# A change to a kernel

A Trainium2 kernel in raw Bass. Each change is traced through the code before it is run; then its result is given, and at the end why.

## The kernel

This version passes the check below. Parts that the changes do not touch are left out, as marked.

~~~python
from contextlib import ExitStack
import concourse.bass as bass
from concourse import mybir
F32 = mybir.dt.float32
F32R = mybir.dt.float32r
BF16 = mybir.dt.bfloat16
I16 = mybir.dt.int16
I32 = mybir.dt.int32
ALU = mybir.AluOpType
ACT = mybir.ActivationFunctionType
AX = mybir.AxisListType
def gps_kernel(nc, x, src, dst, gnn_w, gnn_rows, a_prelu, norm_w, w_qkv, mem_k, mem_v, w_out, b_out,
               out_norm_w, pos_t, scales, value_w, out_wt, out_b, out):
    NODES, D = x.shape
    TP = 125
    T = NODES // TP
# ... lines 17 to 20 left out
    K = D // 128
# ... lines 22 to 27 left out
    J = HEADS // 2
    NMEM = mem_v.shape[0]
    LAYERS = len(gnn_rows)
    EXPERTS = value_w.shape[0]
    U = 4
# ... lines 33 to 35 left out
    ROOT_D = float(D) ** 0.5
    Q_SCALE = float(C) ** -0.5
    stage_k, stage_v, stage_q, stage_o = range(4)
    def stage_r(l):
# ... lines 40 to 45 stand in the diff
    stage_src = {
        stage_k: w_qkv[:, D:2 * D].rearrange(kp, k=K),
        stage_v: w_qkv[:, 2 * D:3 * D].rearrange(kp, k=K),
        stage_q: w_qkv[:, 0:D].rearrange(kp, k=K),
# ... lines 50 to 63 left out
    BW = 512
    JOBS, BANK = [], []
    def take(names, banks):
        for n, name in enumerate(names):
            JOBS.append(name)
# ... lines 69 to 82 stand in the diff
        graph_jobs += [("hT", l, 0), ("hT", l, 1), ("zR", l, 0), ("zR", l, 1), ("hT", l, 2), ("zR", l, 2),
                       ("hT", l, 3), ("hT", l, 4), ("zR", l, 3), ("zR", l, 4)]
    graph_jobs += [("x2T", i) for i in range(T)] + [("d", 1)]
    take(graph_jobs, (6, 7))
    NJ = len(JOBS)
    JOB = {name: n for n, name in enumerate(JOBS)}
    def after(*name):
        return JOB[name] + 1
    SPLIT = [n for n in JOBS if n[0] in ("xrT", "v", "kN", "qT", "oTa", "oTb", "hT", "x2T")]
    def hi_after(*name):
        return SPLIT.index(name) + 1
    SUMS = [((0,), slice(0, SA)), ((1,), slice(0, SA)), ((0, 1), slice(SA, TT)),
            ((2,), slice(0, SA)), ((3,), slice(0, SA)), ((2, 3), slice(SA, TT))]
    LAYER_STEPS = [("add", 0), ("stats", 0), ("add", 1), ("stats", 1), ("norm", 0), ("add", 2), ("stats", 2),
# ... lines 97 to 111 stand in the diff
        def sb(name, shape, dt=F32, stack=ctx):
            return stack.enter_context(nc.sbuf_tensor(name, shape, dt))
        def sem(name):
            return ctx.enter_context(nc.semaphore(name))
        ident = sb("ident", [128, 128])
        ones = sb("ones", [128, 128])
# ... lines 118 to 134 left out
        flag = sb("flag", [1, 1], I32)
        work = sb("work", [128, OHR * 2 * T * OHW], BF16)
        onehot = work[:, :].rearrange("p (u s n) -> p u s n", u=OHR, s=2)
        workf = work[:, :].bitcast(F32)
        def scratch(n):
# ... lines 140 to 145 stand in the diff
        xm_t = sb("xm", [128, T * BW])
        xm = xm_t[0:TP, :].rearrange("p (t n) -> p t n", t=T)
        k_exp = xm_t[:, 0:J * TT].rearrange("p (j n) -> p j n", j=J)
        R = [[sb(f"r{n}_{part}", [128, T * BW], F32R) for part in ("hi", "lo")] for n in range(3)]
# ... lines 150 to 160 left out
        pos_hl = [a[:, 0:K * EXPERTS].rearrange("p (k n) -> p k n", k=K) for a in R[2]]
        split_w = [[sb(f"w{n}_{part}", [128, K, D], F32R) for part in ("hi", "lo")] for n in range(2)]
        layer_rows = sb("layer_rows", [TP, 2, 3, D])
        b_out_row = sb("b_out_row", [TP, D])
# ... lines 165 to 167 left out
        p2_row = sb("p2_row", [TP, EXPERTS])
# ... lines 169 to 175 left out
        pos = sb("pos", [128, K, EXPERTS])
# ... lines 177 to 182 left out
        mo_norm = sb("mo_norm", [TP, 3, T])
# ... lines 184 to 189 left out
        x2_sq = sb("x2_sq", [TP, T])
        a_max = sb("a_max", [TP, T])
        a_sum = sb("a_sum", [TP, T])
        raw = [sb(f"raw{n}", [128, K, D]) for n in range(2)]
        graph = ExitStack()
# ... lines 195 to 200 stand in the diff
        def bank(*name):
            return bank_at(BANK[JOB[name]])
        def transposed(b):
            return b[:, 0:K * TW].rearrange("p (k n) -> p k n", k=K)
        def count_psum(b):
            first = (4 + 2 * (b % 2)) * BW
# ... lines 207 to 213 left out
        expert_bank = bank_at
        dots_bank = bank_at(T)
# ... lines 216 to 226 left out
        x_again = sem("x_again")
# ... lines 228 to 230 left out
        pos_loaded = sem("pos_loaded")
        raw_loaded = [sem(f"raw_loaded{n}") for n in range(U)]
        stage_hi = sem("stage_hi")
        stage_split = sem("stage_split")
# ... lines 235 to 247 left out
        expert_split = sem("expert_split")
# ... lines 249 to 255 left out
        mo_scaled = sem("mo_scaled")
# ... lines 257 to 265 left out
        bank_full = sem("bank_full")
        bank_free = sem("bank_free")
# ... lines 268 to 275 left out
        h_ready = sem("h_ready")
# ... lines 277 to 279 left out
        pos_sq_ready = sem("pos_sq_ready")
        xm_ready = sem("xm_ready")
# ... lines 282 to 289 stand in the diff
        tile_full = sem("tile_full")
        tile_free = sem("tile_free")
# ... lines 292 to 301 left out
        def _(sp):
            def load_stage(s):
                n = s - PRE
                if 2 <= s < PRE + 2:
# ... lines 306 to 315 stand in the diff
            sp.dma_start(edges_i[:, 0, :], src.rearrange("(c p) -> c p", p=TP)).then_inc(edges_loaded, 16)
            sp.dma_start(edges_i[:, 1, :], dst.rearrange("(c p) -> c p", p=TP)).then_inc(edges_loaded, 16)
            sp.dma_start(h[:, :, :], x.rearrange("(t p) n -> p t n", p=TP)).then_inc(x_loaded, 16)
            load_stage(0)
            load_stage(1)
            sp.dma_start(nw_col[:, :], norm_w.rearrange("(p k) -> p k", k=K)).then_inc(mem_loaded, 16)
            sp.dma_start(memk[:, :, :], mem_k.rearrange("(j p) m -> p j m", p=128)).then_inc(mem_loaded, 16)
            sp.dma_start(memv[:, :], mem_v).then_inc(mem_loaded, 16)
            def row(dest, source, done):
                sp.dma_start(dest, source.partition_broadcast(TP)).then_inc(done, 16)
# ... lines 326 to 329 left out
            sp.dma_start(a_col[:, :], a_prelu.partition_broadcast(128)).then_inc(rows_loaded, 16)
# ... lines 331 to 333 left out
            sp.dma_start(pos[:, :, :], pos_t.rearrange(kp, k=K)).then_inc(pos_loaded, 16)
# ... lines 335 to 337 left out
            sp.wait_ge(bank_full, after("qT", T - 1))
            sp.dma_start(xm, x.rearrange("(t p) n -> p t n", p=TP)).then_inc(x_again, 16)
            for s in range(5, 8):
                load_stage(s)
            for l in range(2, LAYERS):
                sp.wait_ge(h_ready, T * (l - 1))
                for n, source in enumerate(gnn_rows[l]):
                    row(layer_rows[:, l % 2, n, :], source, layer_rows_loaded[l % 2])
            for s in range(8, PRE + 2 * U):
# ... lines 347 to 353 stand in the diff
            load_stage(stage_out)
            for i in range(T):
                sp.wait_ge(out_ready, i + 1)
                sp.dma_start(out[i * TP:(i + 1) * TP, :], xm[:, i, :]).then_inc(stored, 16)
            sp.wait_ge(stored, 16 * T)
        @block.gpsimd
        def _(pool):
            steps = [0]
            def link(ins):
                steps[0] += 1
                ins.then_inc(pool_step, 1)
                pool.wait_ge(pool_step, steps[0])
# ... lines 366 to 379 left out
            pool.memset(ones[:, :], 1.0).then_inc(const_ready, 1)
# ... lines 381 to 384 left out
            def split_stage(s):
                pool.wait_ge(stage_hi, s + 1)
                hi, lo = split_w[s % 2]
                pool.tensor_tensor(lo[:, :, :], raw[raw_slot(s)][:, :, :], hi[:, :, :].bitcast(F32),
                                   ALU.subtract).then_inc(stage_split, 1)
            def h_lo(l, i):
                pool.wait_ge(h_hi_ready, T * l + i + 1)
                pool.tensor_tensor(h_r[1][:, i, :], h[:, i, :], h_r[0][:, i, :].bitcast(F32), ALU.subtract)\
                    .then_inc(h_split, 1)
            def h_bias(l, i):
                pool.wait_ge(bank_full, after("hT", l, i))
# ... lines 396 to 403 left out
            for s in (stage_k, stage_v, stage_q):
                split_stage(s)
            q_scale(0)
            q_scale(1)
            split_stage(stage_o)
# ... lines 409 to 436 stand in the diff
            def link(ins):
                steps[0] += 1
                ins.then_inc(act_step, 1)
                act.wait_ge(act_step, steps[0])
            def wait_stage_used(s):
                if s < PRE:
                    last = {stage_k: ("kTb", J - 1), stage_v: ("v", T - 1), stage_q: ("q", T - 1),
                            stage_o: ("mo", T - 1)}
                    last |= {stage_r(l): ("zR", l, T - 1) for l in range(LAYERS)}
                    if s in last:
                        act.wait_ge(bank_full, after(*last[s]))
                    else:
                        act.wait_ge(layer_full, T * ((s - 5) // 2 + 1))
                else:
                    act.wait_ge(tile_full, T * (s - PRE + 1))
            def split_stage(s):
                act.wait_ge(raw_loaded[raw_slot(s)], 16 * raw_loads(s))
                if s >= 2:
                    wait_stage_used(s - 2)
                act.activation(split_w[s % 2][0][:, :, :], raw[raw_slot(s)][:, :, :], ACT.Copy)\
                   .then_inc(stage_hi, 1)
            def ln_std_of(n):
                act.wait_ge(var_ready, n + 1)
                act.activation(ln_std[:, n:n + 1], mean_var[:, n, 1:2], ACT.Sqrt, bias=ln_eps[:, :])\
                   .then_inc(std_ready, 1)
            def hi_of(job, dest, source):
                act.wait_ge(bank_full, after(*job))
                act.activation(dest, source, ACT.Copy).then_inc(hi_ready, 1)
            def hi_of_tile(job, i, dest):
                hi_of(job, dest[0][:, :, i * TW:i * TW + TP], transposed(bank(*job))[:, :, 0:TP])
            def h_hi(l, i):
                if l == 0:
                    act.wait_ge(xn_ready, i + 1)
                else:
                    act.wait_ge(h_ready, T * (l - 1) + i + 1)
                act.activation(h_r[0][:, i, :], h[:, i, :], ACT.Copy).then_inc(h_hi_ready, 1)
            def adj_hi_of(b):
                act.wait_ge(counted, b + 1)
                act.activation(adj[0][:, :, b * TW:(b + 1) * TW], count_psum(b)[:, :, 0:TW], ACT.Copy)\
                   .then_inc(adj_hi, 1)
# ... lines 477 to 484 left out
            def xr_hi(i):
                act.wait_ge(bank_full, after("xrT", i))
                for k in range(K):
                    ins = act.activation(xr_c[0][:, k, i * TW:i * TW + TP], transposed(bank("xrT", i))[:, k, 0:TP],
                                         ACT.Copy, scale=nw_col[:, k:k + 1])
                ins.then_inc(hi_ready, 1)
# ... lines 491 to 497 stand in the diff
            link(ins)
            act.activation(xr_norm[:, 1, :], xr_norm[:, 0, :], ACT.Sqrt).then_inc(xr_norm_ready, 1)
# ... lines 500 to 505 stand in the diff
                xr_hi(i)
            split_stage(stage_k)
            adj_hi_of(1)
            xr_hi(T - 1)
            split_stage(stage_v)
# ... lines 511 to 523 left out
            def q_exp(i):
                act.wait_ge(bank_free, after("q", i))
                act.activation(xm[:, i, :], xm[:, i, :], ACT.Exp).then_inc(q_exp_ready, 1)
            q_exp(0)
            q_exp(1)
            act.wait_ge(bank_free, after("ctx", 0))
            act.activation(ctx_hl[0][:, :, :], ctx_f, ACT.Copy).then_inc(ctx_hi_ready, 1)
# ... lines 531 to 535 left out
            for j in range(J):
                hi_of(("oTa", j), o_c[0][:, j, 0:SA], bank("oTa", j)[:, 0:SA])
                hi_of(("oTb", j), o_c[0][:, j, SA:TT], bank("oTb", j)[:, 0:SB])
            split_stage(stage_r(0))
            for i in range(T):
# ... lines 541 to 566 stand in the diff
                                       accum_out=x2_sq[:, i:i + 1]).then_inc(x2_sq_ready, 1)
                    elif step == "hT":
# ... lines 569 to 597 stand in the diff
                act.activation(acc_c[0][:, :, i * TW:i * TW + TP], transposed(tail_bank("aT", i))[:, :, 0:TP],
                               ACT.Copy).then_inc(tail_hi, 1)
        @block.vector
        def _(dve):
            steps = [0]
            def link(ins):
                steps[0] += 1
                ins.then_inc(dve_step, 1)
                dve.wait_ge(dve_step, steps[0])
            def minus_hi(dest, source, hi):
                return dve.tensor_tensor(dest, source, hi.bitcast(F32), ALU.subtract)
            def split_expert(n):
                s = PRE + n
                dve.wait_ge(stage_hi, s + 1)
                minus_hi(split_w[s % 2][1][:, :, :], raw[raw_slot(s)][:, :, :], split_w[s % 2][0][:, :, :])\
                    .then_inc(expert_split, 1)
            def lo_of(job, pair, source, at):
                dve.wait_ge(hi_ready, hi_after(*job))
                minus_hi(at(pair[1]), source, at(pair[0])).then_inc(bank_free, 1)
# ... lines 617 to 624 left out
            def ln_stats(n, source):
                link(dve.bn_stats(bn6[:, n, :], source))
                dve.bn_aggr(mean_var[:, n, :], bn6[:, n, :]).then_inc(var_ready, 1)
            def ln_rstd_of(n, last=None):
                last = n if last is None else last
                dve.wait_ge(std_ready, last + 1)
# ... lines 631 to 646 left out
            dve.tensor_scalar(cand[:, 0, :], block_no[:, 0, :], extent[:, 0:1], group_no[:, 0:1],
                              ALU.is_le, ALU.mult).then_inc(cand_ready, 1)
            dve.tensor_scalar(cand[:, 1, :], block_no[:, 1, :], extent[:, 1:2], group_no[:, 1:2],
                              ALU.is_gt, ALU.mult).then_inc(cand_ready, 1)
            dve.wait_ge(edges_loaded, 32)
            dve.tensor_copy(edges_f[:, :, :], edges_i[:, :, :]).then_inc(edges_cast, 1)
            dve.wait_ge(bank_full, after("range", 0))
            dve.tensor_reduce(cand_max[:, :], bank("range", 0)[0:2 * T, 0:EG], AX.X, ALU.max).then_inc(bank_free, 1)
            dve.wait_ge(bank_full, after("edgeT", 0))
            dve.tensor_copy(edge[:, :, :], bank("edgeT", 0)[0:TP, 0:2 * EC].rearrange("p (s c) -> p s c", s=2))\
               .then_inc(bank_free, 1)
            dve.wait_ge(bank_full, after("range", 1))
# ... lines 659 to 662 left out
            dve.tensor_copy(bounds[:, :, :], bounds_f[:, :, :]).then_inc(bank_free, 1)
            dve.wait_ge(bank_free, after("range", 1))
# ... lines 665 to 668 left out
            def onehot_loop(b):
                with dve.Fori(*group_range[b]) as g:
                    so_far = dve.snap(built)
                    for u in range(OHR):
                        dve.wait_ge(slots_free, so_far + (u + 1))
                        onehots(g * OHR + u, u, b)
                    dve.reg_add(built, built, OHR)
            def adj_lo_of(b):
                dve.wait_ge(adj_hi, b + 1)
                at = slice(b * TW, (b + 1) * TW)
                minus_hi(adj[1][:, :, at], count_psum(b)[:, :, 0:TW], adj[0][:, :, at]).then_inc(adj_split, 1)
            def k_max_of(j):
                for n, (name, width) in enumerate((("kTa", SA), ("kTb", SB))):
                    dve.wait_ge(bank_full, after(name, j))
# ... lines 683 to 685 left out
                link(dve.tensor_reduce(k_max[:, j, 2:3], memk[:, j, :], AX.X, ALU.max))
                dve.tensor_reduce(k_neg[:, j:j + 1], k_max[:, j, :], AX.X, ALU.max, negate=True)\
                   .then_inc(k_max_ready, 1)
            def k_sum_of(j):
                dve.wait_ge(k_exp_ready, j + 1)
# ... lines 691 to 706 stand in the diff
                for k in range(K):
                    at = slice(i * TW, i * TW + TP)
                    ins = dve.scalar_tensor_tensor(out=xr_c[1][:, k, at], in0=transposed(bank("xrT", i))[:, k, 0:TP],
                                                   scalar=nw_col[:, k:k + 1], in1=xr_c[0][:, k, at].bitcast(F32),
                                                   op0=ALU.mult, op1=ALU.subtract)
                ins.then_inc(bank_free, 1)
# ... lines 713 to 719 left out
            onehot_loop(4)
            adj_lo_of(3)
            k_sum_of(1)
            k_max_of(2)
            adj_lo_of(4)
# ... lines 725 to 730 stand in the diff
            dve.wait_ge(bank_full, after("cnt", 0))
            in_degree = bank("cnt", 0)[0:TP, 0:2 * T].rearrange("p (t n) -> p t n", n=2)[:, :, 0:1]
            dve.tensor_reduce(cnt_max[:, :], in_degree, AX.XY, ALU.max).then_inc(cnt_max_ready, 1)
            link(dve.tensor_scalar(rcnt[:, :].unsqueeze(2), in_degree, 1.0, None, ALU.max))
            dve.reciprocal(rcnt[:, :], rcnt[:, :]).then_inc(bank_free, 1)
            dve.wait_ge(bank_full, after("flag", 0))
# ... lines 737 to 742 stand in the diff
            dve.tensor_copy(memk_n[:, :], bank("kM", 0)[0:NMEM, :]).then_inc(bank_free, 1)
            def per_head(a):
                return a.rearrange("p (h c) -> p h c", c=C)
            def q_shift(i):
                dve.wait_ge(bank_full, after("q", i))
                link(dve.tensor_reduce(q_max[:, i, :], per_head(bank("q", i)[0:TP, :]), AX.X, ALU.max))
                dve.tensor_tensor(per_head(xm[:, i, :]), per_head(bank("q", i)[0:TP, :]),
                                  q_max[:, i, :].unsqueeze(2).to_broadcast([TP, HEADS, C]), ALU.subtract)\
                   .then_inc(bank_free, 1)
            def q_softmax(i):
# ... lines 753 to 755 left out
                dve.tensor_scalar(q_sum[:, i, :], q_sum[:, i, :], Q_SCALE, None, ALU.mult).then_inc(q_sum_ready, 1)
            q_shift(0)
            q_shift(1)
            dve.wait_ge(bank_full, after("ctx", 0))
            ctx_psum = bank("ctx", 0).rearrange("p (j e) -> p j e", j=J)
            for half in range(2):
                at = slice(C * half, C * half + C)
                ins = dve.tensor_tensor(ctx_f[at, :, at], ctx_psum[at, :, at],
# ... lines 764 to 766 left out
            ins.then_inc(bank_free, 1)
# ... lines 768 to 778 left out
                lo_of_tile(("qT", i), i, q_c)
            for j in range(J):
# ... lines 781 to 802 stand in the diff
                    dve.wait_ge(h_split, i + 1)
                    rest = layer_rows[:, 0, 0, :]
# ... lines 805 to 807 left out
                dve.tensor_tensor(h[:, i, :], bank("zR", l, i)[0:TP, :], rest, ALU.add).then_inc(bank_free, 1)
# ... lines 809 to 811 left out
            for l in range(LAYERS):
                last = l == LAYERS - 1
# ... lines 814 to 820 left out
                for step, i in LAST_STEPS if last else LAYER_STEPS:
                    if step == "add":
                        dve.wait_ge(layer_full, T * l + i + 1)
                        dve.wait_ge(bank_free, after("zR", l, i))
                        dve.scalar_tensor_tensor(out=h[:, i, :], in0=layer_bank(i)[0:TP, :],
                                                 scalar=rcnt[:, i:i + 1], in1=h[:, i, :],
                                                 op0=ALU.mult, op1=ALU.add).then_inc(layer_free, 1)
# ... lines 828 to 830 left out
                    elif step == "norm":
                        n = ln_index(1 + l, i)
                        tmp = scratch(0)[0:TP, :]
                        dve.wait_ge(var_ready, n + 1)
                        dve.scalar_tensor_tensor(out=h[:, i, :], in0=h[:, i, :], scalar=mean_var[:, n, 0:1],
                                                 in1=gain_row, op0=ALU.subtract, op1=ALU.mult)
                        ln_rstd_of(n)
                        link(dve.scalar_tensor_tensor(out=h[:, i, :], in0=h[:, i, :], scalar=ln_rstd[:, n:n + 1],
                                                      in1=shift_row, op0=ALU.mult, op1=ALU.add))
# ... lines 840 to 850 stand in the diff
                        ln_rstd_of(n)
                        ln_apply(n, h[:, i, :], xm[:, i, :]).then_inc(x2n_ready, 1)
                    elif step == "hT":
                        lo_of_tile(("hT", l + 1, i), i, h_c)
                    elif step == "zR":
# ... lines 856 to 875 stand in the diff
            link(dve.tensor_tensor(attn_t[:, :, :], attn_t[:, :, :],
                                   scales_row[:, :].unsqueeze(1).to_broadcast([TP, T, EXPERTS]), ALU.mult))
            for t in range(T):
                dve.tensor_reduce(a_max[:, t:t + 1], attn_t[:, t, :], AX.X, ALU.max, negate=True)\
                   .then_inc(logits_ready, 1)
            dve.wait_ge(exps_ready, T)
            link(dve.reciprocal(a_sum[:, :], a_sum[:, :]))
            for t in range(T):
# ... lines 884 to 891 stand in the diff
                    dve.wait_ge(tile_full, before + (t + 1))
                    dve.wait_ge(tile_free, before + (t + 1 - T))
# ... lines 894 to 900 stand in the diff
            with dve.Fori(1, EXPERTS // U - 1) as i:
                for u in range(U):
                    gather(i * (U * T) + u * T, i * U + u)
                    m = u + 2
                    dve.wait_ge(stage_hi, i * U + (PRE + m + 1))
                    minus_hi(split_w[u % 2][1][:, :, :], raw[m % U][:, :, :], split_w[u % 2][0][:, :, :])\
                        .then_inc(expert_split, 1)
# ... lines 908 to 924 left out
        def _(pe):
            def start_job(name):
                n = JOB[name]
                last = [m for m in range(n) if BANK[m] == BANK[n]]
                if last:
                    pe.wait_ge(bank_free, last[-1] + 1)
                return bank(*name)
# ... lines 932 to 945 left out
            def transposes(job, source):
# ... lines 947 to 949 left out
                ins.then_inc(bank_full, 1)
            pe.wait_ge(const_ready, 1)
            pe.wait_ge(cand_ready, 2)
            pe.transpose(start_job(("range", 0))[0:2 * T, 0:EG], cand[:, :, :].rearrange("p s b -> p (s b)"),
                         ident[0:EG, 0:EG]).then_inc(bank_full, 1)
# ... lines 955 to 958 left out
            ins.then_inc(bank_full, 1)
            pe.wait_ge(bank_free, after("range", 0))
# ... lines 961 to 992 left out
            def k_job(j):
                for name, at in (("kTa", slice(0, SA)), ("kTb", slice(SA, TT))):
# ... lines 995 to 999 left out
                    ins.then_inc(bank_full, 1)
            def project(job, i, s, lhs):
                ins = tile_product(start_job(job)[0:TP, :], lhs, i, weights(s))
                ins.then_inc(bank_full, 1)
# ... lines 1004 to 1011 left out
            pe.wait_ge(stage_split, stage_k + 1)
            pe.wait_ge(bank_free, after("xrT", T - 1))
# ... lines 1014 to 1020 left out
            pe.wait_ge(stage_split, stage_v + 1)
# ... lines 1022 to 1028 left out
                        ins = pe.matmul(b[0:TP, 2 * t:2 * t + 2], adj[part][:, i, t * TW:t * TW + TP], ones_r[:, :],
                                        start=i == 0 and part == 0, stop=i == T - 1 and part == 1)
# ... lines 1031 to 1036 stand in the diff
                for j in range(J):
                    ins = pe.transpose(b[0:TP, 128 * j:128 * j + 128], k_exp[:, j, i * TW:i * TW + TP], ident[:, :])
                ins.then_inc(bank_full, 1)
# ... lines 1040 to 1042 left out
            ins.then_inc(bank_full, 1)
            pe.wait_ge(stage_split, stage_q + 1)
            for i in range(2):
                project(("q", i), i, stage_q, xr_c)
            pe.wait_ge(bank_free, after("kM", 0))
# ... lines 1048 to 1054 left out
            ins.then_inc(bank_full, 1)
            for i in range(2, T):
                project(("q", i), i, stage_q, xr_c)
            for i in range(T):
# ... lines 1059 to 1065 left out
                ins.then_inc(bank_full, 1)
            pe.wait_ge(bank_free, after("qT", T - 1))
            for j in range(J):
                for name, at in (("oTa", slice(0, SA)), ("oTb", slice(SA, TT))):
                    b = start_job((name, j))
                    three_pass(b[:, 0:at.stop - at.start], pair(ctx_hl, slice(None), j), pair(q_c, slice(None), j, at),
                               True, True).then_inc(bank_full, 1)
            pe.wait_ge(bank_free, after("oTb", J - 1))
            pe.wait_ge(stage_split, stage_o + 1)
            def root_job(l, i):
                pe.wait_ge(bank_free, after("hT", l, i))
# ... lines 1077 to 1087 stand in the diff
            has_low = pe.value_load(flag[0:1, 0:1], min_val=0, max_val=1)
            def sum_source(l, i):
# ... lines 1090 to 1098 left out
                for n, (chunks, at) in enumerate(SUMS):
                    for c, m in enumerate(chunks):
                        width = at.stop - at.start
                        for part in range(2):
                            ins = pe.matmul(sum_bank(n)[:, c * width:(c + 1) * width], h_r[part][:, i, m::K],
                                            adj[0][:, i, at], start=i == 0 and c == 0 and part == 0,
                                            stop=i == T - 1, skip_group_check=True)
                    if i == T - 1:
                        ins.then_inc(sums_full, 1)
# ... lines 1108 to 1114 stand in the diff
                    root_job(0, 2)
            for l in range(LAYERS):
                root_job(l, 3)
                root_job(l, 4)
                pe.wait_ge(stage_split, stage_l(l) + 1)
                pe.wait_ge(sums_free, len(SUMS) * (l + 1))
                def layer_tile(i):
                    tile_product(layer_bank(i)[0:TP, :], s_c, i, weights(stage_l(l))).then_inc(layer_full, 1)
# ... lines 1123 to 1130 stand in the diff
                        transposes(("hT", l + 1, i), lambda k: h[:, i, k::K])
                    turn(0)
                    layer_tile(T - 1)
                    turn(1)
                    pe.wait_ge(stage_split, stage_r(l + 1) + 1)
# ... lines 1136 to 1147 left out
            def dots(b, i):
                pe.wait_ge(bank_free, after("x2T", i))
# ... lines 1150 to 1154 left out
            def dots_early(i):
                ins = dots(dots_bank[0:TP, i * EXPERTS:(i + 1) * EXPERTS], i)
                if i == T - 2:
# ... lines 1158 to 1189 stand in the diff
            def tail_transposes(i):
                pe.wait_ge(tile_free, T * (EXPERTS - 1) + i + 1)
                b = transposed(tail_bank("aT", i))
                for k in range(K):
# ... lines 1194 to 1200 stand in the diff
                pe.wait_ge(tail_free, i + 1)
                tile_product(tail_bank("fo", i)[0:TP, :], acc_c, i, weights(stage_out)).then_inc(tail_full, 1)
# ... lines 1203 to 1234 left out
~~~

## The check

Each version is built for the chip and then run in the instruction-level simulator with its race detector on. The run must end, and the outputs must be finite and agree with the reference within bounds. A version can fail by a data race, a semaphore race, a deadlock, NaN or inf, wrong values, a read of memory that it has not written, or a refusal by the build. The simulator fills memory that was never written with NaN and refuses most reads of bytes that still belong to an earlier tile. The race detector takes semaphore waits and drains, with what follows from them, as order. Queue order serves between TensorE's matmuls and transposes, except in the row-tile case below; on another engine it does not order a compute instruction's write after an earlier compute instruction's read, whatever the distance. It also counts as data races, when nothing orders them, two engines on one PSUM bank and 32-partition quadrant, reads included; two matmuls from different row tiles of one tiling mode into one bank and quadrant; and two Pool instructions in which different Q7 cores both read or both write the same 16 partitions, the cores being counted from each operand's start partition. A wait on an engine's compute instruction covers its earlier compute instructions. Most reads of SBUF or PSUM bytes last written under another tensor's name are refused, padding included.

## Change 1, to the kernel above

~~~diff
--- before.py
+++ after.py
@@ -40,6 +40,7 @@
         return 4 + 2 * l
     def stage_l(l):
         return 5 + 2 * l
+    BY_DVE = 3
     PRE = 4 + 2 * LAYERS
     stage_out = PRE + EXPERTS
     kp = "(p k) n -> p k n"
@@ -69,14 +70,14 @@
             BANK.append(banks[n % len(banks)])
     kt = [[("kTa", j), ("kTb", j)] for j in range(J)]
     take([("range", 0), ("edgeT", 0), ("range", 1)] + [("xrT", i) for i in range(T)]
-         + kt[0] + kt[1] + kt[2] + kt[3] + [("v", i) for i in range(T)] + [("cnt", 0), ("flag", 0)], range(4))
+         + kt[0] + kt[1] + kt[2] + kt[3] + [("v", i) for i in range(T)] + [("cnt", 0), ("flag", 0), ("p2", 0)], range(4))
     mix = [("kN", i) for i in range(T)] + [("kM", 0)]
     mix += [("q", 0), ("q", 1), ("ctx", 0)] + [("q", i) for i in range(2, T)]
     for i in range(T):
         mix += [("hT", 0, i), ("qT", i)]
     for j in range(J):
         mix += [("oTa", j), ("oTb", j)]
-    mix += [("mo", i) for i in range(T)] + [("p2", 0)]
+    mix += [("mo", i) for i in range(T)]
     take(mix, [(n + 3) % BANKS for n in range(BANKS)])
     graph_jobs = [("zR", 0, i) for i in range(T)]
     for l in range(1, LAYERS):
@@ -97,15 +98,16 @@
                    ("norm", 1), ("add", 3), ("hT", 0), ("stats", 3), ("add", 4), ("hT", 1), ("norm", 2),
                    ("zR", 0), ("stats", 4), ("norm", 3), ("zR", 1), ("hT", 2), ("norm", 4), ("zR", 2),
                    ("hT", 3), ("hT", 4)]
-    LAST_STEPS = [("add", 0), ("stats", 0), ("add", 1), ("stats", 1), ("norm", 0), ("add", 2), ("norm2", 0),
-                  ("stats", 2), ("norm", 1), ("add", 3), ("x2T", 0), ("norm2", 1), ("stats", 3), ("add", 4),
-                  ("norm", 2), ("x2T", 1), ("norm2", 2), ("stats", 4), ("norm", 3), ("x2T", 2), ("norm2", 3),
-                  ("norm", 4), ("x2T", 3), ("norm2", 4), ("x2T", 4)]
+    LAST_STEPS = [("add", 0), ("stats", 0), ("add", 1), ("stats", 1), ("norm", 0), ("add", 2), ("stats", 2),
+                  ("norm", 1), ("stats2", 0), ("add", 3), ("norm2", 0), ("stats", 3), ("stats2", 1), ("add", 4),
+                  ("norm", 2), ("x2T", 0), ("norm2", 1), ("stats", 4), ("stats2", 2), ("norm", 3), ("x2T", 1),
+                  ("norm2", 2), ("stats2", 3), ("norm", 4), ("x2T", 2), ("norm2", 3), ("stats2", 4),
+                  ("x2T", 3), ("norm2", 4), ("x2T", 4)]
     def ln_index(group, i):
         if group < LAYERS:
             return group * T + i
-        order = [step for step in LAST_STEPS if step[0] in ("stats", "norm")]
-        return LAYERS * T + order.index((("stats", "norm")[group - LAYERS], i))
+        order = [step for step in LAST_STEPS if step[0] in ("stats", "stats2")]
+        return LAYERS * T + order.index((("stats", "stats2")[group - LAYERS], i))
     NLN = (LAYERS + 2) * T
     ctx = ExitStack()
     with ctx:
@@ -140,6 +142,8 @@
             return workf[:, n * BW:(n + 1) * BW]
         ctx_f = scratch(2).rearrange("p (j e) -> p j e", j=J)
         act_dump = scratch(3)
+        def mo_tmp(i):
+            return scratch(i % 3)[0:TP, :]
         pos_sq = scratch(4).rearrange("p (k n) -> p k n", k=K)
         attn_t = sb("attn", [TP, T, EXPERTS])
         h = sb("h", [TP, T, D])
@@ -195,6 +199,9 @@
         adj = [sb(f"adj_{part}", [TP, T, TT], F32R, graph) for part in ("hi", "lo")]
         graph.close()
         raw += [sb(f"raw{n}", [128, K, D]) for n in range(2, U)]
+        first = sb("first", [TP, T - 1, D])
+        def first_tile(t):
+            return first[:, t, :] if t < T - 1 else scratch(1)[0:TP, :]
         psum = ctx.enter_context(nc.psum_tensor("psum", [128, BANKS * BW], F32))
         def bank_at(n):
             return psum[:, (n % BANKS) * BW:(n % BANKS + 1) * BW]
@@ -282,8 +289,10 @@
         pos_hi_ready = sem("pos_hi_ready")
         pos_split = sem("pos_split")
         x2n_ready = sem("x2n_ready")
+        x2_ready = sem("x2_ready")
+        dots_scaled = sem("dots_scaled")
+        first_taken = sem("first_taken")
         x2_sq_ready = sem("x2_sq_ready")
-        dist_sq_ready = sem("dist_sq_ready")
         dist_ready = sem("dist_ready")
         logits_ready = sem("logits_ready")
         exps_ready = sem("exps_ready")
@@ -306,10 +315,10 @@
                     sp.wait_ge(stage_split, s - 1)
                 elif 2 <= n < U:
                     sp.wait_ge(sums_full, len(SUMS) * LAYERS)
-                elif U <= n < U + 2:
+                elif U <= n < U + BY_DVE:
                     sp.wait_ge(stage_split, s - U + 1)
-                elif n >= U + 2:
-                    sp.wait_ge(expert_split, n - U - 1)
+                elif n >= U + BY_DVE:
+                    sp.wait_ge(expert_split, n - U - BY_DVE + 1)
                 source = stage_src[s] if s in stage_src else value_w[n].rearrange(kp, k=K)
                 sp.dma_start(raw[raw_slot(s)][:, :, :], source).then_inc(raw_loaded[raw_slot(s)], 16)
             sp.dma_start(groups_i[:, :], dst.rearrange("(g e) -> g e", g=EG)).then_inc(groups_loaded, 16)
@@ -347,7 +356,7 @@
                 load_stage(s)
             with sp.Fori(2, EXPERTS // U) as i:
                 for u in range(U):
-                    sp.wait_ge(expert_split, i * U + (u - U - 1))
+                    sp.wait_ge(expert_split, i * U + (u - U - BY_DVE + 1))
                     sp.dma_start(raw[u][:, :, :],
                                  value_w[bass.ds(i * U + u, 1)].rearrange("o (p k) n -> p (o k) n", k=K))\
                       .then_inc(raw_loaded[u], 16)
@@ -409,28 +418,34 @@
             for i in range(2, T):
                 q_scale(i)
             split_stage(stage_r(0))
-            for i in range(T):
-                h_lo(0, i)
-            pool.wait_ge(x_again, 16)
-            for i in range(T):
-                pool.wait_ge(mo_scaled, i + 1)
-                pool.tensor_tensor(xm[:, i, :], xm[:, i, :], scratch(i % 2)[0:TP, :], ALU.add)\
-                    .then_inc(xm_ready, 1)
+            for i in range(T + 2):
+                if i < T:
+                    h_lo(0, i)
+                if i == 2:
+                    pool.wait_ge(x_again, 16)
+                if i >= 2:
+                    pool.wait_ge(mo_scaled, i - 1)
+                    pool.tensor_tensor(xm[:, i - 2, :], xm[:, i - 2, :], mo_tmp(i - 2), ALU.add)\
+                        .then_inc(xm_ready, 1)
             split_stage(stage_l(0))
             for l in range(1, LAYERS):
                 pool.wait_ge(layer_rows_loaded[l % 2], 48 * (l // 2 + 1))
+                split_stage(stage_r(l))
                 for step, i in LAYER_STEPS:
                     if step == "norm":
                         h_lo(l, i)
                     elif step == "hT":
                         h_bias(l, i)
-                    if (step, i) == ("norm", 1):
-                        split_stage(stage_r(l))
                 split_stage(stage_l(l))
             pool.wait_ge(pos_hi_ready, 1)
             pool.tensor_tensor(pos_hl[1], pos[:, :, :], pos_hl[0].bitcast(F32), ALU.subtract).then_inc(pos_split, 1)
             split_stage(PRE)
-            split_stage(PRE + 1)
+            for i in range(T):
+                pool.wait_ge(h_ready, T * (LAYERS - 1) + i + 1)
+                pool.tensor_tensor(xm[:, i, :], xm[:, i, :], h[:, i, :], ALU.add).then_inc(x2_ready, 1)
+                if i == 2:
+                    split_stage(PRE + 1)
+            split_stage(PRE + 2)
         @block.scalar
         def _(act):
             steps = [0]
@@ -491,7 +506,6 @@
             act.wait_ge(eps_ready, 1)
             for i in range(T):
                 ln_std_of(ln_index(0, i))
-            adj_hi_of(0)
             for i in range(T):
                 act.wait_ge(xn_ready, i + 1)
                 ins = act.activation(xm[:, i, :], h[:, i, :], ACT.Square, accum_out=xr_norm[:, 0, i:i + 1])
@@ -500,6 +514,7 @@
             act.wait_ge(xr_scale_ready, 1)
             for i in range(T):
                 act.activation(xm[:, i, :], h[:, i, :], ACT.Copy, scale=xr_norm[:, 2, i:i + 1]).then_inc(xr_ready, 1)
+            adj_hi_of(0)
             act.wait_ge(pads_ready, 4)
             act.wait_ge(mem_loaded, 48)
             for i in range(T - 1):
@@ -541,26 +556,33 @@
                 h_hi(0, i)
             def mo_rms(i):
                 act.wait_ge(bank_free, after("mo", i))
-                link(act.activation(act_dump[0:TP, :], scratch(i % 2)[0:TP, :], ACT.Square,
+                link(act.activation(act_dump[0:TP, :], mo_tmp(i), ACT.Square,
                                     accum_out=mo_norm[:, 0, i:i + 1]))
                 act.activation(mo_norm[:, 1, i:i + 1], mo_norm[:, 0, i:i + 1], ACT.Sqrt)\
                    .then_inc(mo_norm_ready, 1)
             for i in range(T):
                 mo_rms(i)
             split_stage(stage_l(0))
+            def take_first(t):
+                act.wait_ge(tile_full, t + 1)
+                act.activation(first_tile(t), expert_bank(t)[0:TP, :], ACT.Copy).then_inc(first_taken, 1)
             for l in range(LAYERS):
                 for n, (chunks, at) in enumerate(SUMS):
                     act.wait_ge(sums_full, len(SUMS) * l + n + 1)
                     act.activation(sum_part(s_c[0], n), sum_psum(n), ACT.Copy).then_inc(sums_hi, 1)
                 last = l == LAYERS - 1
+                if last:
+                    act.wait_ge(pos_loaded, 16)
+                    act.wait_ge(bank_full, after("zR", l, T - 1))
+                    act.activation(pos_hl[0], pos[:, :, :], ACT.Copy).then_inc(pos_hi_ready, 1)
+                split_stage(stage_r(l + 1))
                 for step, i in LAST_STEPS if last else LAYER_STEPS:
                     if step == "stats":
                         ln_std_of(ln_index(1 + l, i))
-                    elif step == "norm":
-                        if last:
-                            ln_std_of(ln_index(1 + LAYERS, i))
-                        else:
-                            h_hi(l + 1, i)
+                    elif step == "stats2":
+                        ln_std_of(ln_index(1 + LAYERS, i))
+                    elif step == "norm" and not last:
+                        h_hi(l + 1, i)
                     elif step == "norm2":
                         act.wait_ge(x2n_ready, i + 1)
                         act.activation(act_dump[0:TP, :], h[:, i, :], ACT.Square,
@@ -569,29 +591,32 @@
                         hi_of_tile(("hT", l + 1, i), i, h_c)
                     elif step == "x2T":
                         hi_of_tile(("x2T", i), i, x2_c)
-                    if (step, i) == ("norm", 1):
-                        if last:
-                            act.wait_ge(pos_loaded, 16)
-                            act.wait_ge(bank_full, after("zR", l, T - 1))
-                            act.activation(pos_hl[0], pos[:, :, :], ACT.Copy).then_inc(pos_hi_ready, 1)
-                        split_stage(stage_r(l + 1))
+                    if step == "x2T" and i >= 2:
+                        take_first(i - 2)
+                    if (step, i) == ("norm2", 0):
+                        split_stage(PRE + 1)
                 if not last:
                     split_stage(stage_l(l + 1))
-            split_stage(PRE + 1)
-            act.wait_ge(dist_sq_ready, 1)
+            for t in range(T):
+                act.wait_ge(dots_scaled, 1 if t < T - 1 else 2)
+                ins = act.activation(attn_t[:, t, :], attn_t[:, t, :], ACT.Relu, bias=x2_sq[:, t:t + 1])
+            link(ins)
             act.activation(attn_t[:, :, :], attn_t[:, :, :], ACT.Sqrt).then_inc(dist_ready, 1)
+            take_first(T - 2)
+            take_first(T - 1)
+            split_stage(PRE + 2)
             for t in range(T):
                 act.wait_ge(logits_ready, t + 1)
                 act.activation(attn_t[:, t, :], attn_t[:, t, :], ACT.Exp, bias=a_max[:, t:t + 1],
                                accum_out=a_sum[:, t:t + 1]).then_inc(exps_ready, 1)
             with act.Fori(0, EXPERTS // U - 1) as i:
                 for u in range(U):
-                    m = u + 2
+                    m = u + BY_DVE
                     slot = m % U
                     act.wait_ge(raw_loaded[slot], i * 16 + 16 * raw_loads(PRE + m))
                     act.wait_ge(tile_full, i * (U * T) + (m - 1) * T)
-                    act.activation(split_w[u % 2][0][:, :, :], raw[slot][:, :, :], ACT.Copy).then_inc(stage_hi, 1)
-            for s in range(PRE + EXPERTS - U + 2, stage_out + 1):
+                    act.activation(split_w[m % 2][0][:, :, :], raw[slot][:, :, :], ACT.Copy).then_inc(stage_hi, 1)
+            for s in range(PRE + EXPERTS - U + BY_DVE, stage_out + 1):
                 split_stage(s)
             for i in range(T):
                 act.wait_ge(tail_full, tail_after("aT", i))
@@ -691,16 +716,16 @@
                 link(dve.tensor_reduce(k_rsum[:, j:j + 1], k_sum[:, j, :], AX.X, ALU.add))
                 dve.reciprocal(k_rsum[:, j:j + 1], k_rsum[:, j:j + 1]).then_inc(bank_free, 2)
             dve.wait_ge(iota_ready, 4)
-            onehot_loop(0)
             dve.wait_ge(x_loaded, 16)
             for i in range(T):
                 ln_stats(ln_index(0, i), h[:, i, :])
             ln_rstd_of(ln_index(0, 0), ln_index(0, T - 1))
             for i in range(T):
                 ln_apply(ln_index(0, i), h[:, i, :], h[:, i, :]).then_inc(xn_ready, 1)
-            adj_lo_of(0)
             dve.wait_ge(xr_norm_ready, 1)
             root_d_over(xr_norm, slice(0, T), xr_scale_ready)
+            onehot_loop(0)
+            adj_lo_of(0)
             onehot_loop(1)
             for i in range(T):
                 dve.wait_ge(hi_ready, hi_after("xrT", i))
@@ -725,6 +750,8 @@
             k_sum_of(2)
             k_max_of(3)
             dve.memset(ctx_f, 0.0)
+            dve.wait_ge(pos_loaded, 16)
+            dve.tensor_tensor(pos_sq, pos[:, :, :], pos[:, :, :], ALU.mult).then_inc(pos_sq_ready, 1)
             k_sum_of(3)
             for i in range(T):
                 lo_of(("v", i), v_r, bank("v", i)[0:TP, :], lambda a: a[:, i, :])
@@ -737,6 +764,8 @@
             link(dve.tensor_reduce(flag_f[:, :], bank("flag", 0)[0:1, 0:TP], AX.X, ALU.max))
             link(dve.tensor_scalar(flag[:, :], flag_f[:, :], EXACT, None, ALU.is_gt))
             dve.tensor_copy(flag_f[:, :], flag_f[:, :]).then_inc(bank_free, 1)
+            dve.wait_ge(bank_full, after("p2", 0))
+            dve.tensor_copy(p2_row[:, :], bank("p2", 0)[0:TP, 0:EXPERTS]).then_inc(bank_free, 1)
             for i in range(T):
                 lo_of(("kN", i), kn_r, bank("kN", i)[0:TP, :], lambda a: a[:, i, :])
             dve.wait_ge(bank_full, after("kM", 0))
@@ -781,22 +810,21 @@
                 lo_of(("oTa", j), o_c, bank("oTa", j)[:, 0:SA], lambda a: a[:, j, 0:SA])
                 lo_of(("oTb", j), o_c, bank("oTb", j)[:, 0:SB], lambda a: a[:, j, SA:TT])
             dve.wait_ge(rows_loaded, 80)
-            dve.wait_ge(pos_loaded, 16)
-            dve.tensor_tensor(pos_sq, pos[:, :, :], pos[:, :, :], ALU.mult).then_inc(pos_sq_ready, 1)
-            def attention_out(i):
-                tmp = scratch(i % 2)[0:TP, :]
+            def biased(i):
                 dve.wait_ge(bank_full, after("mo", i))
-                if i >= 2:
-                    dve.wait_ge(xm_ready, i - 1)
-                dve.tensor_tensor(tmp, bank("mo", i)[0:TP, :], b_out_row[:, :], ALU.add).then_inc(bank_free, 1)
+                if i >= 3:
+                    dve.wait_ge(xm_ready, i - 2)
+                dve.tensor_tensor(mo_tmp(i), bank("mo", i)[0:TP, :], b_out_row[:, :], ALU.add).then_inc(bank_free, 1)
+            def rms_scaled(i):
                 dve.wait_ge(mo_norm_ready, i + 1)
                 root_d_over(mo_norm, slice(i, i + 1))
-                dve.scalar_tensor_tensor(out=tmp, in0=tmp, scalar=mo_norm[:, 2, i:i + 1],
+                dve.scalar_tensor_tensor(out=mo_tmp(i), in0=mo_tmp(i), scalar=mo_norm[:, 2, i:i + 1],
                                          in1=out_norm_row[:, :], op0=ALU.mult, op1=ALU.mult).then_inc(mo_scaled, 1)
-            for i in range(T):
-                attention_out(i)
-            dve.wait_ge(bank_full, after("p2", 0))
-            dve.tensor_copy(p2_row[:, :], bank("p2", 0)[0:TP, 0:EXPERTS]).then_inc(bank_free, 1)
+            biased(0)
+            for i in range(1, T):
+                biased(i)
+                rms_scaled(i - 1)
+            rms_scaled(T - 1)
             def root_product(l, i):
                 dve.wait_ge(bank_full, after("zR", l, i))
                 if l == 0:
@@ -840,11 +868,9 @@
                         link(dve.tensor_scalar(tmp, h[:, i, :], 0.0, a_col[0:TP, 0:1], ALU.min, ALU.mult))
                         dve.scalar_tensor_tensor(out=h[:, i, :], in0=h[:, i, :], scalar=0.0, in1=tmp,
                                                  op0=ALU.max, op1=ALU.add).then_inc(h_ready, 1)
-                        if last:
-                            dve.wait_ge(h_ready, T * l + i + 1)
-                            dve.wait_ge(xm_ready, i + 1)
-                            link(dve.tensor_tensor(xm[:, i, :], xm[:, i, :], h[:, i, :], ALU.add))
-                            ln_stats(ln_index(1 + LAYERS, i), xm[:, i, :])
+                    elif step == "stats2":
+                        dve.wait_ge(x2_ready, i + 1)
+                        ln_stats(ln_index(1 + LAYERS, i), xm[:, i, :])
                     elif step == "norm2":
                         n = ln_index(1 + LAYERS, i)
                         dve.wait_ge(var_ready, n + 1)
@@ -856,20 +882,14 @@
                         root_product(l + 1, i)
                     elif step == "x2T":
                         lo_of_tile(("x2T", i), i, x2_c)
-            dve.wait_ge(x2_sq_ready, T)
-            def squares(t):
-                return dve.tensor_scalar(attn_t[:, t, :], p2_row[:, :], x2_sq[:, t:t + 1], None, ALU.add)
-            for t in range(T):
-                link(squares(t))
             dve.wait_ge(dots_full, 1)
-            dots = dots_bank[0:TP, :].rearrange("p (t n) -> p t n", n=EXPERTS)
-            link(dve.scalar_tensor_tensor(out=attn_t[:, 0:4, :], in0=dots, scalar=-2.0, in1=attn_t[:, 0:4, :],
-                                          op0=ALU.mult, op1=ALU.add))
+            dve.scalar_tensor_tensor(out=attn_t[:, 0:T - 1, :], in0=dots_bank[0:TP, :].rearrange(
+                "p (t n) -> p t n", n=EXPERTS), scalar=-2.0,
+                in1=p2_row[:, :].unsqueeze(1).to_broadcast([TP, T - 1, EXPERTS]),
+                op0=ALU.mult, op1=ALU.add).then_inc(dots_scaled, 1)
             dve.wait_ge(bank_full, after("d", 1))
-            dve.scalar_tensor_tensor(out=attn_t[:, 4, :], in0=bank("d", 1)[0:TP, 0:EXPERTS], scalar=-2.0,
-                                     in1=attn_t[:, 4, :], op0=ALU.mult, op1=ALU.add).then_inc(bank_free, 1)
-            dve.wait_ge(bank_free, NJ)
-            dve.tensor_scalar(attn_t[:, :, :], attn_t[:, :, :], 0.0, None, ALU.max).then_inc(dist_sq_ready, 1)
+            dve.scalar_tensor_tensor(out=attn_t[:, T - 1, :], in0=bank("d", 1)[0:TP, 0:EXPERTS], scalar=-2.0,
+                                     in1=p2_row[:, :], op0=ALU.mult, op1=ALU.add).then_inc(dots_scaled, 1)
             dve.wait_ge(dist_ready, 1)
             link(dve.tensor_scalar(attn_t[:, :, :], attn_t[:, :, :], 0.1, None, ALU.add))
             link(dve.reciprocal(attn_t[:, :, :], attn_t[:, :, :]))
@@ -884,8 +904,8 @@
                 ins = dve.tensor_scalar(attn_t[:, t, :], attn_t[:, t, :], a_sum[:, t:t + 1], None, ALU.mult)
             link(ins)
             for t in range(T):
-                dve.wait_ge(tile_full, t + 1)
-                dve.tensor_scalar(h[:, t, :], expert_bank(t)[0:TP, :], attn_t[:, t, 0:1], None, ALU.mult)\
+                dve.wait_ge(first_taken, t + 1)
+                dve.tensor_scalar(h[:, t, :], first_tile(t), attn_t[:, t, 0:1], None, ALU.mult)\
                    .then_inc(tile_free, 1)
             def gather(before, expert):
                 for t in range(T):
@@ -894,7 +914,6 @@
                     dve.scalar_tensor_tensor(out=h[:, t, :], in0=expert_bank(t)[0:TP, :],
                                              scalar=attn_t[:, t, bass.ds(expert, 1)], in1=h[:, t, :],
                                              op0=ALU.mult, op1=ALU.add).then_inc(tile_free, 1)
-            split_expert(2)
             for n in range(1, U):
                 gather(n * T, n)
                 split_expert(n + 2)
@@ -1031,6 +1050,11 @@
             ins.then_inc(bank_full, 1)
             pe.wait_ge(cnt_max_ready, 1)
             pe.transpose(start_job(("flag", 0))[0:1, 0:TP], cnt_max[:, :], ident[0:TP, 0:TP]).then_inc(bank_full, 1)
+            pe.wait_ge(pos_sq_ready, 1)
+            b = start_job(("p2", 0))
+            for k in range(K):
+                ins = pe.matmul(b[0:TP, 0:EXPERTS], ones[:, 0:TP], pos_sq[:, k, :], start=k == 0, stop=k == K - 1)
+            ins.then_inc(bank_full, 1)
             for i in range(T):
                 pe.wait_ge(k_exp_ready, J)
                 b = start_job(("kN", i))
@@ -1077,11 +1101,6 @@
                 tile_product(start_job(("zR", l, i))[0:TP, :], h_c, i, weights(stage_r(l))).then_inc(bank_full, 1)
             for i in range(T):
                 project(("mo", i), i, stage_o, o_c)
-            pe.wait_ge(pos_sq_ready, 1)
-            b = start_job(("p2", 0))
-            for k in range(K):
-                ins = pe.matmul(b[0:TP, 0:EXPERTS], ones[:, 0:TP], pos_sq[:, k, :], start=k == 0, stop=k == K - 1)
-            ins.then_inc(bank_full, 1)
             def turn_x2(i):
                 pe.wait_ge(x2n_ready, i + 1)
                 transposes(("x2T", i), lambda k: h[:, i, k::K])
@@ -1108,7 +1127,7 @@
             pe.wait_ge(stage_split, stage_r(0) + 1)
             root_job(0, 0)
             root_job(0, 1)
-            pe.wait_ge(bank_free, after("p2", 0))
+            pe.wait_ge(bank_free, after("mo", T - 1))
             for i in range(T):
                 sum_source(0, i)
                 if i == 0:
@@ -1123,8 +1142,8 @@
                 for i in range(T - 1):
                     layer_tile(i)
                 if l + 1 == LAYERS:
+                    layer_tile(T - 1)
                     turn_x2(0)
-                    layer_tile(T - 1)
                 else:
                     def turn(i):
                         pe.wait_ge(h_ready, T * l + i + 1)
@@ -1158,32 +1177,37 @@
                     ins.then_inc(dots_full, 1)
             def expert_tile(slot, t):
                 tile_product(expert_bank(t)[0:TP, :], x2_c, t, weights(slot)).then_inc(tile_full, 1)
-            turn_x2(1)
             pe.wait_ge(pos_split, 1)
             dots_early(0)
+            turn_x2(1)
             dots_early(1)
-            turn_x2(2)
-            dots_early(2)
             pe.wait_ge(layer_free, T * LAYERS)
             pe.wait_ge(stage_split, PRE + 1)
             expert_tile(0, 0)
+            turn_x2(2)
+            dots_early(2)
+            expert_tile(0, 1)
             turn_x2(3)
             dots_early(3)
+            expert_tile(0, 2)
             turn_x2(4)
             dots(start_job(("d", 1))[0:TP, 0:EXPERTS], T - 1).then_inc(bank_full, 1)
-            for t in range(1, T):
+            for t in range(3, T):
                 expert_tile(0, t)
             for n in range(1, U):
-                if n == 1:
-                    pe.wait_ge(stage_split, PRE + 2)
+                if n < BY_DVE:
+                    pe.wait_ge(stage_split, PRE + n + 1)
                 else:
-                    pe.wait_ge(expert_split, n - 1)
+                    pe.wait_ge(expert_split, n - BY_DVE + 1)
                 for t in range(T):
-                    pe.wait_ge(tile_free, T * (n - 1) + t + 1)
+                    if n == 1:
+                        pe.wait_ge(first_taken, t + 1)
+                    else:
+                        pe.wait_ge(tile_free, T * (n - 1) + t + 1)
                     expert_tile(n, t)
             with pe.Fori(1, EXPERTS // U) as it:
                 for u in range(U):
-                    pe.wait_ge(expert_split, it * U + (u - 1))
+                    pe.wait_ge(expert_split, it * U + (u - BY_DVE + 1))
                     for t in range(T):
                         pe.wait_ge(tile_free, it * (U * T) + ((u - 1) * T + t + 1))
                         expert_tile(u, t)
@@ -1194,7 +1218,7 @@
                     ins = pe.transpose(b[:, k, 0:TP], h[:, i, k::K], ident[0:TP, 0:TP])
                 ins.then_inc(tail_full, 1)
             tail_transposes(0)
-            pe.wait_ge(expert_split, EXPERTS - 1)
+            pe.wait_ge(expert_split, EXPERTS - BY_DVE + 1)
             for i in range(T):
                 if i + 1 < T:
                     tail_transposes(i + 1)
~~~

### Trace

1. Hunks in diff order.
 - `BY_DVE = 3`; job `p2` moves from the end of `mix` to after `flag`.
 - `LAST_STEPS` gains `stats2`; `ln_index` counts `stats`/`stats2`.
 - `mo_tmp(i)` is scratch(i%3). `first` has shape [TP, T-1, D]; `first_tile(T-1)` is scratch(1).
 - Semaphores `x2_ready`, `dots_scaled`, `first_taken` arrive; `dist_sq_ready` goes.
 - SP: load waits use BY_DVE.
 - Pool: `h_lo` is interleaved with the `xm` adds, `stage_r` splits move earlier, Pool does `xm += h` and splits PRE+2.
 - ScalarE: `adj_hi_of(0)` moves later; `pos_hl`, stage_r(l+1) and PRE+1 splits move earlier; `take_first`, Relu and the loop with m=u+3 are new.
 - VectorE: `onehot_loop(0)` moves later, `pos_sq` and the `p2` copy earlier; attention output is pipelined; distances and the first gather are rewritten.
 - TensorE: `p2` moves, the last `layer_tile` precedes `turn_x2(0)`, expert tiles and dots interleave, expert waits change.

2. Job numbering. The code implies T=5, J=4, K=4. The first list is 3+5+8+5+2=23 jobs, so `p2` is job 23 on bank 3. Its predecessor there is `v` 3 (job 19); `kN` 0 follows on bank 3. TensorE runs cnt, flag, p2, kN, and VectorE frees in that order, so both counters follow the job order. `mix` keeps its banks. The `mo` jobs use banks 1 to 5, and the new wait `after("mo", T - 1)` still protects the sums.

3. Does early `pos_sq` overwrite live one-hots in scratch(4)? It follows `adj_lo_of(4)`, which waits `adj_hi` 5, which waits `counted` 5, so all counting matmuls are over. Its wait on `pos_loaded` depends on what SP issues before `pos`. Lines 331 to 333 are left out; the printed lines show no cycle. TensorE waits `pos_sq_ready` before reading.

4. `onehot_loop(0)` now follows layer norm 0. VectorE there needs ScalarE's `std_ready` and `xr_norm_ready`, neither needing `counted`, since `adj_hi_of(0)` also moved after the `xr` copies. No ring forms.

5. Attention output. VectorE runs biased 0, 1, rms 0, biased 2, rms 1, biased 3. `biased(3)` waits `xm_ready` 1, Pool's read of tile 0; ScalarE's read of it was covered by `mo_norm_ready` 1. `biased(4)` waits 2. Pool waits `mo_scaled, i - 1` at i=2 for tile 0, and 5 at i=6 for tile 4. Its `h_lo` needs only ScalarE's `h_hi`, issued before `mo_rms`. Scratch(2) held `ctx_f`; its readers fed `ctx_hl`, and the oTa product of `ctx_hl` came back to VectorE through `bank_full`. That closes the reuse.

6. Stage splits. ScalarE splits stage_r(l+1) before layer l's steps, waiting for `zR(l,4)`. TensorE issues `root_job(l,3)` and `(l,4)` at the top of layer l, needing the previous layer's `hT`, and VectorE frees `zR` before its steps. The raw load needs earlier splits only. Pool splits stage_r(l) then stage_l(l), so `stage_split` stays ascending. `pos_hl[0]` keeps its wait on `zR(l,T-1)`.

7. `LAST_STEPS`. For every i, norm i precedes stats2 i, which precedes norm2 i, which precedes x2T i. ScalarE walks the same list, so `var_ready` and `std_ready` match `ln_index`. VectorE's stats2 waits `x2_ready, i + 1`. Pool needs `h_ready` of the last layer. Pool rereads `xm` that it wrote earlier: its later stage_l(0) split led through TensorE's `layer_full` and VectorE's `h_ready` back to Pool, which orders it. Removed with the old block is a wait on `h_ready`; the next norm rewrites scratch(0), but its preceding `link` covers the old read.

8. Could Pool block at `split_stage(PRE + 1)` after tile 2? It needs ScalarE at norm2 0, which of Pool's `xm += h` adds needs only the first, `x2_ready` 1. ScalarE then needs `layer_full` 5L, and TensorE now finishes `layer_tile(T-1)` before `turn_x2(0)`. Progress holds.

9. TensorE tail: turn 0, dots 0, turn 1, dots 1, tile (0,0), turn 2, dots 2, tile 1, turn 3, dots 3, tile 2, turn 4, d, tiles 3 and 4. ScalarE takes tile 0 after x2T 2, tile 1 after x2T 3, tile 2 after x2T 4; each tile precedes the next turn, so none is unreachable. dots 1 needs x2T 1 freed; VectorE does so before norm2 2. Tile (0,2) needs x2T 2, awaited by dots 2. Tile (1,t) waits `first_taken` t+1, so ScalarE's PSUM read precedes the rewrite.

10. Bytes of `first`. With D=512, raw 2 and 3 take 16384 and `first` 8192, 24576 in all. The freed `adj` pair holds 2·5·TT·4, at least 25000 with TT≥625, so `first` lies in old adjacency bytes. ScalarE writes after `tile_full`, which follows TensorE's last `adj` reads. Each row of `first` read was written under that name. Scratch(1) was last read by Pool for tile 4; VectorE's `x2_ready` waits and then `dots_scaled` put ScalarE's write after that.

11. Does Relu read `x2_sq` too soon after ScalarE's own accumulate? Each Square precedes `hi_of_tile` x2T 4 on ScalarE. VectorE waits that `hi_ready` before the dots scaling, and ScalarE waits `dots_scaled`, so the chain returns. `link(ins)` orders Relu before Sqrt. The arithmetic is still max(p2 − 2·dot + x2, 0). The scale has one PSUM input, which the Trainium skill's PSUM page allows VectorE. Dropping `bank_free` from `d` leaves no printed waiter.

12. Expert counts. Pool splits 0, 1, 2; VectorE's expert e is count e−2. TensorE n=2 waits `stage_split` PRE+3; n=3 waits 1; loop it=1,u=0 waits 2 (expert 4); the end waits EXPERTS−2, stage_out's count. SP n=6 waits `stage_split` PRE+3 (expert 2), n=7 waits 1 (expert 3), n=8 waits 2 (expert 4). ScalarE i=0 handles 3 to 6 on slots 3,0,1,2; the last trip ends at EXPERTS−2 and the remainder starts at EXPERTS−1. `tile_full ≥ (m−1)T` means expert m−2 is finished. VectorE splits 3,4,5 then 6 onward. `stage_hi` and parity agree.

13. First gather: five `tile_free` increments remain, so n=2 waits 6 upward and gather 1 waits t+1. `split_stage(PRE + 2)` waits `tile_full` 5, reachable before any `tile_free`.

14. Weighing. The riskiest new access is ScalarE writing `first` and scratch(1) over reused bytes, closed by `tile_full` and `dots_scaled`. The residual doubt is the hidden SP order around `pos`. No fault was found; the forecast is a pass.

Verdict before the run: it passes the check (chance of passing: 80 in 100).

### Result

The version passed the check.

## Why change 1 passed

A near version was refused by the build:

~~~text
AssertionError: ran out of SBUF while allocating tensor first (dt.float32[125, 5, 512]); need 10240B, have 9024B (base=220320, top=229344)
  line 1244, in kernel: gps_kernel(
  line 202, in gps_kernel: first = sb("first", [TP, T, D])
  line 115, in sb: return stack.enter_context(nc.sbuf_tensor(name, shape, dt))
~~~

From that version to this one:

~~~diff
--- before.py
+++ after.py
@@ -200,5 +200,7 @@
         graph.close()
         raw += [sb(f"raw{n}", [128, K, D]) for n in range(2, U)]
-        first = sb("first", [TP, T, D])
+        first = sb("first", [TP, T - 1, D])
+        def first_tile(t):
+            return first[:, t, :] if t < T - 1 else scratch(1)[0:TP, :]
         psum = ctx.enter_context(nc.psum_tensor("psum", [128, BANKS * BW], F32))
         def bank_at(n):
@@ -564,5 +566,5 @@
             def take_first(t):
                 act.wait_ge(tile_full, t + 1)
-                act.activation(first[:, t, :], expert_bank(t)[0:TP, :], ACT.Copy).then_inc(first_taken, 1)
+                act.activation(first_tile(t), expert_bank(t)[0:TP, :], ACT.Copy).then_inc(first_taken, 1)
             for l in range(LAYERS):
                 for n, (chunks, at) in enumerate(SUMS):
@@ -904,5 +906,5 @@
             for t in range(T):
                 dve.wait_ge(first_taken, t + 1)
-                dve.tensor_scalar(h[:, t, :], first[:, t, :], attn_t[:, t, 0:1], None, ALU.mult)\
+                dve.tensor_scalar(h[:, t, :], first_tile(t), attn_t[:, t, 0:1], None, ALU.mult)\
                    .then_inc(tile_free, 1)
             def gather(before, expert):
~~~

The tightest point is SBUF space. `first` is allocated after `graph.close()` and two more `raw` tensors. The near version's `first = sb("first", [TP, T, D])` needed 5·512·4 = 10240 bytes per partition. The message gives 9024 free (229344 − 220320), so it was 1216 short. This version's `[TP, T - 1, D]` needs 4·512·4 = 8192, which leaves 832. The deciding rule comes from the message: the allocation must end at or below `top`. The Trainium skill's SBUF page gives 224 KiB active (229376 bytes) and about 208 KiB usable after DMA scratch. The message's `top` is 32 bytes under the active size, and how the scratch is counted is not printed.

The fifth tile goes to `scratch(1)[0:TP, :]`, whose reuse must be ordered. `mo_tmp(4)` is that same scratch, and Pool reads it for its last add of a `mo_tmp` tile into `xm`. Pool's later `x2_ready` increments cover that read. VectorE waits `x2_ready, i + 1` in every `stats2` before it issues the increments of `dots_scaled`. ScalarE waits for `dots_scaled` to reach 2 before `take_first(T - 1)`. `dve.wait_ge(first_taken, t + 1)` then orders the read in the first gather. `first_tile(t)` is used on both sides, so writer and reader name the same place.

On a chip. No chip run of this version is shown, and a pass in the simulator leaves that open.

The trace in hindsight. The forecast was right. One sentence is too strong: step 6 says "The raw load needs earlier splits only", but SP issues the loads from stage 8 on after `sp.wait_ge(h_ready, T * (l - 1))` for every `l` from 2 to `LAYERS - 1`, so they also wait for earlier layers. With the ScalarE split of `stage_r(l + 1)` now ahead of layer `l`'s steps, that wait could have closed a ring; `LAYERS` is not printed, and the pass shows that it did not. Step 10 decided it: its order for `scratch(1)` is the chain that holds, and its sum "24576 in all" against "at least 25000" is sound, with 16384 + 8192 recounted. It used that sum only to place `first` in old adjacency bytes and never stated that the allocation fits; five tiles would have made 26624. TT≥625 rested on left-out lines, as did SP's order around `pos` in step 3. The pass settles the second for the simulator only, and it does not report TT.

To carry over. When a change adds a buffer after a freed group, compare its bytes with the room left between the base at that point and `top`, and when one tile spills into shared scratch, trace the last reader of that scratch to the new writer through a wait.
